# A change to a kernel

A Trainium2 kernel in Tile. Each change is traced through the code before it is run; then its result is given, and at the end why.

## The inputs

The reference program's inputs, by name, type and shape:

~~~text
x: float32 [12500, 128]
src: int32 [212500]
dst: int32 [212500]
edge_weight: float32 [212500]
L0_gnn_W1: float32 [128, 64]
L0_gnn_a_src1: float32 [64]
L0_gnn_a_dst1: float32 [64]
L0_gnn_b1: float32 [64]
L0_gnn_W2: float32 [64, 128]
L0_gnn_a_src2: float32 [128]
L0_gnn_a_dst2: float32 [128]
L0_gnn_b2: float32 [128]
L1_gnn_Wq: float32 [128, 128]
L1_gnn_bq: float32 [128]
L1_gnn_Wk: float32 [128, 128]
L1_gnn_bk: float32 [128]
L1_gnn_Wv: float32 [128, 128]
L1_gnn_bv: float32 [128]
L1_gnn_Wskip: float32 [128, 128]
L1_gnn_bskip: float32 [128]
L1_gnn_Wo: float32 [128, 128]
L1_gnn_bo: float32 [128]
L1_gnn_g1: float32 [128]
L1_gnn_b1: float32 [128]
L1_gnn_Wf1: float32 [128, 512]
L1_gnn_bf1: float32 [512]
L1_gnn_Wf2: float32 [512, 128]
L1_gnn_bf2: float32 [128]
L1_gnn_g2: float32 [128]
L1_gnn_b2: float32 [128]
L2_gnn_Wm: float32 [257, 128]
L2_gnn_bm: float32 [128]
L2_gnn_W1: float32 [256, 128]
L2_gnn_b1: float32 [128]
L2_gnn_W2: float32 [128, 128]
L2_gnn_b2: float32 [128]
~~~

## The kernel

This version passes the check below. Parts that the changes do not touch are left out, as marked.

~~~python
from contextlib import ExitStack
import concourse.bass as bass
import concourse.tile as tile
from concourse import mybir
from concourse.bass import ds
from concourse.masks import make_identity
from concourse._compat import with_exitstack
F32 = mybir.dt.float32
I32 = mybir.dt.int32
BF16 = mybir.dt.bfloat16
F8 = mybir.dt.float8e4
AF = mybir.ActivationFunctionType
# ... lines 13 to 17 left out
E = 212500
P = 128
T = (N + P - 1) // P
# ... lines 21 to 30 left out
NG = (U + GS - 1) // GS
# ... lines 32 to 42 left out
EP = max((U * (T - 1) + U + WF) * P + 1, CP * P)
GT = 7
XW = D + H
# ... lines 46 to 51 left out
def gnn_kernel(ctx, tc, a, out):
# ... lines 53 to 108 left out
    def psum(shape, tag, name):
        pool, banks = ps_now
        return pool.tile(shape, F32, tag=tag, name=name, bufs=banks[tag])
# ... lines 112 to 169 left out
    with tc.tile_pool(name="edges", bufs=1) as ep:
# ... lines 171 to 191 left out
        tail = lambda t: t[E:EP, :].rearrange("(p f) o -> p (f o)", p=1)
        SY.dma_start(tail(src_e), pad)
        SY.dma_start(tail(ew_e), pad)
# ... lines 195 to 198 left out
        SY.dma_start(tail(dst_e), pad2)
# ... lines 200 to 203 left out
        pf = psum([P, P], "mm", "pf")
# ... lines 205 to 208 left out
    with tc.If(r_unsorted > 0):
        sort_edges(tc, a, dram, psum, ident, None, src_e, ew_e, dst_e)
# ... lines 211 to 254 left out
    def chunks(out, x, on):
        o = out.rearrange("p (r b) -> p r b", b=RC)
        for b0 in range(0, RC, 4):
            n = min(4, RC - b0)
            px = psum([P, 4, P], "b", "px")
# ... lines 260 to 283 left out
    def prepared(wp):
# ... lines 285 to 296 left out
        before = dst_e[RC * P - 1:RC * P, :]
# ... lines 298 to 342 left out
        p2 = psum([P, P], "mm", "p2")
# ... lines 344 to 352 left out
        at = wp.tile([1, T], F32, name="at")
        V.scalar_tensor_tensor(at, flag, -float(2 * T), ord_, op0=ALU.mult, op1=ALU.add)
        V.tensor_scalar_add(at, at, float(2 * T - 1))
        yield
        pfl = psum([P, P], "mm", "pfl")
        PE.matmul(pfl[:, :T], ones[0:1, :], flag, start=True, stop=True)
        p3 = psum([P, P], "mm", "p3")
        PE.transpose(p3[:T, 0:1], at, ident[0:1, 0:1])
# ... lines 361 to 393 left out
    def before_gat1(dp, t0, x):
        at = slice(t0, t0 + GT)
        st = dp.tile([P, GT, V.BN_STATS_DIM], F32, name="st")
# ... lines 397 to 403 left out
        rs = RS[:, at]
# ... lines 405 to 407 left out
        V.scalar_tensor_tensor(NM[:, at], mv[:, :, 0], -1.0, rs, op0=ALU.mult, op1=ALU.mult)
        yield
        pm = psum([P, 512], "h", "pm")[:, :GT * (HID + 2)].rearrange("p (t c) -> p t c", t=GT)
        for j0, n in ((0, 4), (4, GT - 4)):
# ... lines 412 to 417 left out
            pt = psum([P, 4, P], "t", "pt")
# ... lines 419 to 430 left out
        V.tensor_copy(AM[:, at, :], pm[:, :, HID:])
        yield
        V.tensor_copy(r[:, :, HID + 1:], AM[:, at, 0:1])
# ... lines 434 to 448 left out
        gens, live, more, turn = iter(gens), [], True, 0
# ... lines 450 to 459 left out
    with tc.manual_schedule(), tc.tile_pool(name="prepared", bufs=1) as wp, \
            tc.tile_pool(name="before", bufs=3) as dp:
# ... lines 462 to 465 left out
        with tc.tile_pool(name="fold", bufs=1) as fp:
            for wx, rows_, cols, n in ((w1x, P, HID, "1"), (w2x, HID, D, "2")):
                pt = psum([P, P], "mm", "pt")
# ... lines 469 to 471 left out
                pv = psum([P, P], "mm", "pv")
                PE.matmul(pv[:rows_, :2], wt, avs[n], start=True, stop=True)
                V.tensor_copy(wx[:, cols:cols + 2], pv[:rows_, :2])
            pt = psum([P, P], "mm", "pt")
# ... lines 476 to 478 left out
            pv = psum([P, P], "mm", "pv")
            PE.matmul(pv, wt, wo, start=True, stop=True)
            V.tensor_add(wres, pv, ident)
            pv = psum([P, P], "mm", "pv")
# ... lines 483 to 490 left out
    with tc.tile_pool(name="prep", bufs=1) as pp:
        n_over = nc.values_load(NOV[0:1, 0:1], min_val=0, max_val=T)
        with tc.For_i(0, n_over) as i:
# ... lines 494 to 503 left out
            r0 = lower(pp, first, tg, P, "pa")
# ... lines 505 to 508 left out
            V.tensor_sub(dg, r1, r0)
            V.tensor_copy(ROWG[:, ds(t, 1)], r0)
            V.tensor_copy(DEGG[:, ds(t, 1)], dg)
            pt = psum([P, P], "mm", "pt")
# ... lines 513 to 520 left out
    def w_(shape, name, bufs=None):
        return work.tile(shape, F32, name=name, bufs=bufs)
    def norm(src, rs, nm):
        st = w_([P, V.BN_STATS_DIM], "st")
# ... lines 525 to 550 left out
    def transposed(src, cols=D):
        pt = psum([P, 512], "mm", "pt")
# ... lines 553 to 569 left out
    def gat_begin(t, hT, wx, c, table):
        pm = psum([P, 512], "mm", "pm")
# ... lines 572 to 604 left out
    def after_gat2(t, r, x):
# ... lines 606 to 612 left out
        pm = psum([P, 512], "mm", "pm")
# ... lines 614 to 632 left out
    def after_attn(t, r, x):
# ... lines 634 to 642 left out
        pt = psum([P, 512], "mm", "pt")
# ... lines 644 to 649 left out
        po = psum([P, 512], "mm", "po")[:, :D]
# ... lines 651 to 659 left out
        pt = psum([P, 512], "mm", "pt")
# ... lines 661 to 665 left out
        pf = psum([P, FF // P, P], "mm", "pf")
# ... lines 667 to 673 left out
        p2 = psum([P, 512], "mm", "p2")[:, :D]
# ... lines 675 to 688 left out
        pm = psum([P, 512], "mm", "pm")
# ... lines 690 to 694 left out
    def after_max(t, r, x):
        yield
        hT = yield from transposed(act_norm(t, x))
        pm = psum([P, 512], "mm", "pm")
# ... lines 699 to 708 left out
        ph = psum([P, 512], "mm", "ph")
# ... lines 710 to 715 left out
        pu = psum([P, 512], "mm", "pu")
# ... lines 717 to 740 left out
    def listed(table, c, begin, chunk, wid, ew=False, dt=F32):
        with tc.tile_pool(name="loop", bufs=1) as lp, tc.tile_pool(name="edge", bufs=1) as ed:
            acc = lp.tile([P, XW], F32, name="l_acc")
# ... lines 744 to 749 left out
            at = lp.tile([P, 1], F32, name="l_at")
# ... lines 751 to 753 left out
            st = {"acc": acc, "m": m, "s": s, "ad": adt, "q": qt, "q3": q3, "h": hr, "deg": deg, "ed": ed,
                  "res": res}
            n_over = nc.values_load(NOV[0:1, 0:1], min_val=0, max_val=T)
            with tc.For_i(0, n_over) as i:
# ... lines 758 to 760 left out
                V.tensor_copy(at, ROWG[:, ds(t, 1)])
                V.tensor_copy(deg, DEGG[:, ds(t, 1)])
                V.tensor_copy(rem, deg)
                with tc.For_i(0, n):
                    pos = lp.tile([P, K], F32, name="l_pos")
                    V.tensor_scalar(pos, jslot, at, float(E - 1), op0=ALU.add, op1=ALU.min)
# ... lines 767 to 790 left out
                    V.tensor_scalar_add(at, at, float(K))
# ... lines 792 to 794 left out
    def gat_listed(table, c):
        def begin(t, st):
            h, m, s, acc, ad, res = (st[k] for k in ("h", "m", "s", "acc", "ad", "res"))
            SY.dma_start(h[:, :c + 2], table[ds(t * P, P), :])
            V.tensor_copy(ad, AD[:, ds(t, 1)])
            V.tensor_copy(acc[:, :c], h[:, :c])
            V.memset(s[:, 0:1], 1.0)
            V.tensor_copy(m[:, 0:1], MX[:, ds(t, 1)])
            def end():
                V.tensor_copy(res[:, :c], acc[:, :c])
                V.tensor_copy(res[:, c:c + 1], s[:, 0:1])
            return end
        def chunk(g, mk, ng, st):
            m, s, acc, ad, ed = (st["m"][:, 0:1], st["s"][:, 0:1], st["acc"][:, :c], st["ad"],
# ... lines 809 to 819 left out
            ex = ed.tile([P, K], F32, name="ex")
# ... lines 821 to 830 left out
            V.scalar_tensor_tensor(acc, acc, corr, red[:, :c], op0=ALU.mult, op1=ALU.add)
        listed(table, c + 2, begin, chunk, c + 1)
    def attn_listed():
        def begin(t, st):
            SY.dma_start(st["q3"], tq[ds(t * P, P), :])
            joined(st["q"], st["q3"], D)
            V.memset(st["acc"], 0.0)
            V.memset(st["m"], -BIG)
            def end():
                V.tensor_copy(st["res"], st["acc"])
            return end
        def chunk(g, mk, ng, st):
            m, acc, q, ed = st["m"], st["acc"], st["q"], st["ed"]
# ... lines 844 to 863 left out
            a3 = acc.rearrange("p (h d) -> p h d", h=H)
            V.tensor_mul(a3, a3, corr.unsqueeze(2).to_broadcast([P, H, HV]))
            V.tensor_add(acc, acc, red)
        listed(tkv, D + XW, begin, chunk, XW)
    def plain_listed(table, c, init, ew, chunk):
        def begin(t, st):
            V.memset(st["acc"], init)
            def end():
                V.tensor_copy(st["res"][:, :D], st["acc"][:, :D])
# ... lines 873 to 876 left out
        listed(table, c, begin, whole, D + 1, ew=ew)
    def max_chunk(g, mk, ng, st):
        acc, ew, ed = st["acc"][:, :D], st["ew"], st["ed"]
        for j in range(K):
            V.scalar_tensor_tensor(g[:, j, :], st["ww"], ew[:, j:j + 1], g[:, j, :],
                                   op0=ALU.mult, op1=ALU.add)
        V.tensor_add(g, g, ng.unsqueeze(2).to_broadcast([P, K, D]))
        red = ed.tile([P, D], F32, name="red")
        V.reduce_max(red, over_slots(g), AX.X)
        V.tensor_max(acc, acc, red)
    def sum_chunk(g, mk, ng, st):
        acc, ed = st["acc"][:, :D], st["ed"]
        V.tensor_mul(g, g, mk.unsqueeze(2).to_broadcast([P, K, D]))
        red = ed.tile([P, D], F32, name="red")
        V.reduce_sum(red, over_slots(g), AX.X)
        V.tensor_add(acc, acc, red)
    def chunks_of(u):
        return min(U, CH - u * U)
    def groups_of(u):
        n = chunks_of(u)
        return [(c, min(GS, n - c)) for c in range(0, n, GS)]
    def by4(tag, name):
        return psum([P, 512], tag, name).rearrange("p (j e) -> p j e", e=P)
    def one_hot(out, pm):
        S.activation(out, pm[:, :out.shape[1], :], AF.Relu, scale=-1.0, bias=ones[:, 0:1],
                     saturate=False)
    def per_node(f, c, n):
        pm = by4("pm", "pm_st")
        PE.matmul(pm[:, :n, :].rearrange("p j e -> p (j e)"), NF, f[:, c * P:(c + n) * P],
                  start=True, stop=True)
        return pm
    def per_edge(f, c, n):
        pm = by4("pm", "pm_se")
        for j in range(n):
            PE.matmul(pm[:, j, :], f[:, (c + j) * P:(c + j + 1) * P], NF, start=True, stop=True)
        return pm
    RG = 4
    RU = RG * NG
    def last_rows(pool):
        tn_i = pool.tile([T, 1], I32, name="tn_i", bufs=1)
        V.tensor_scalar(tn_i, nid_i[:T, 0:1], -P, None, op0=ALU.mult)
        tn1 = pool.tile([T, 1], F32, name="tn1", bufs=1)
        V.tensor_copy(tn1, tn_i)
        yield
        n = 4 * P
        o1 = pool.tile([T, n], BF16, name="lo1", bufs=1)
        V.memset(o1, 1.0)
        for c0 in range(0, EW, n):
            n = min(n, EW - c0)
            rd_ = pool.tile([T, 4 * P + 1], F32, name="lrd")
            k = max(0, WB * P - c0)
            if k:
                V.memset(rd_[0:1, :k], -1.0)
            if k < n + 1:
                e0 = c0 + k - WB * P
                SY.dma_start(rd_[0:1, k:n + 1],
                             dst_e[e0:e0 + n + 1 - k, :].rearrange("(p f) o -> p (f o)", p=1))
            at1 = dst_e[(U - WB) * P + c0:(U - WB) * P + c0 + 1, :]
            SY.dma_start(rd_[1:, :n + 1],
                         bass.AP(at1.tensor, at1.offset, [[U * P, T - 1], [1, n + 1]]))
            for i in range(4):
                yield
            lst = pool.tile([T, 4 * P], F32, name="lst")[:, :n]
            V.tensor_tensor(lst, rd_[:, 1:n + 1], rd_[:, :n], ALU.not_equal)
            yield
            dl = pool.tile([T, 4 * P], F32, name="ldl")[:, :n]
            V.tensor_scalar(dl, rd_[:, :n], tn1, FAR, op0=ALU.add, op1=ALU.min)
            yield
            V.tensor_scalar(dl, dl, -1.0, -FAR, op0=ALU.max, op1=ALU.add)
            yield
            V.tensor_tensor(dl, dl, lst, ALU.mult)
            yield
            V.tensor_scalar_add(dl, dl, FAR)
            yield
            xb = pool.tile([T, 4 * P], BF16, name="lxb")[:, :n]
            S.copy(xb, dl)
            hi, lo = yield from square(pool, dl, [T, n], f"lq{n}")
            for k, y in enumerate((o1[:, :n], o1[:, :n], xb, hi, lo)):
                SY.dma_start(last_d[:, k, c0:c0 + n], y)
            yield
# ... lines 957 to 968 stand in the diff
            yield
        def x_load(self, t):
            if self.source is not None:
                self.x[t] = features(self.source, t, self.width)
            yield
        def gather(self, u, i):
            c, n = groups_of(u)[i]
            g = self.pool.tile([P, GS, self.wid], self.dt, name="g", bufs=self.bufs)
            for j in range(n):
                k = u * U + c + j
                GP.indirect_dma_start(
                    out=g[:, j, :], out_offset=None, in_=self.table,
                    in_offset=bass.IndirectOffsetOnAxis(ap=IDX[:, k:k + 1], axis=0))
            self.gs[u, i] = g
            yield
        def one_hots(self, u, name):
            return self.pool.tile([P, VW, P], F8, name=name)
        def node_hots(self, u):
            st = self.one_hots(u, "st")
            SY.dma_start(st.rearrange("p w n -> p (w n)"), st_d[u])
            return st
        def tile_load(self, t):
            if self.made:
                se = self.se[t] = self.one_hots(t, "se")
                SY.dma_start(se.rearrange("p w n -> p (w n)"), se_d[t])
            else:
                f = self.fa[t] = self.pool.tile([5, EW], BF16, name="fa")
                SY.dma_start(f, self.feats[t])
            yield
        def batches(self, t):
            ws = [w for w in range(VW) if 0 <= t * U + w - WB < CH]
            return [ws[i:i + 4] for i in range(0, len(ws), 4)]
# ... lines 1001 to 1008 stand in the diff
            elif b == 0:
                self.se[t] = self.one_hots(t, "se")
                if t in (0, T - 1):
                    V.memset(self.se[t], 0.0)
            if not self.made:
                pm = per_edge(self.fa[t], ws[0], len(ws))
            yield
            if not self.whole:
                se = self.se[t][:, at, :]
            if self.made:
                S.copy(se, self.se[t][:, at, :])
            else:
                one_hot(se, pm)
            if not self.whole and b == n - 1:
                SY.dma_start(se_d[t], self.se[t].rearrange("p w n -> p (w n)"))
            yield
            for j, w in enumerate(ws):
                x, i = self.rhs[t * U + w - WB]
                m = x.shape[2]
                PE.matmul(acc[:, :m], se[:, j, :], x[:, i, :], start=(b == 0 and j == 0),
# ... lines 1029 to 1035 stand in the diff
            r = yield from self.result(t, acc)
            yield
            yield from post(t, r, self.x.pop(t, None))
        def listed_too(self, t, r):
            w = self.wids
            V.copy_predicated(r[:, :w], FLAG[:, t:t + 1].to_broadcast([P, w]), self.gt[:, :w])
        def summed(self, acc, w):
            r = self.pool.tile([P, XW], F32, name="r")
            if self.whole:
                S.copy(r[:, :w], acc[:, :w])
                yield
            else:
                r3 = self.pool.tile([P, 2, XW], F32, name="r3")
                S.copy(r3[:, :, :w], acc[:, w:3 * w].rearrange("p (i c) -> p i c", i=2))
                yield
                V.tensor_add(r[:, :w], acc[:, :w], r3[:, 0, :w])
                V.tensor_add(r[:, :w], r[:, :w], r3[:, 1, :w])
            return r
    def edge_pass(name, table, wid, dt, wids, work_of, post, extra=()):
        nonlocal ps_now
        w = work_of
        with tc.tile_pool(name=name, bufs=2) as pool, \
                tc.tile_pool(name="ps_" + name, bufs=1, space=PSUM) as pp, tc.manual_schedule():
            ps_now, w.pool, w.table, w.wid, w.dt, w.wids = (pp, w.banks), pool, table, wid, dt, wids
            cal = {}
            def at(r, rank, g):
                cal.setdefault(r, []).append((rank, g))
# ... lines 1063 to 1079 stand in the diff
                at(rt + RU - 4, 1, w.ends(u, post))
            for g in extra:
                at(0, 1, g(pool))
            live, r = [], min(cal)
            while live or cal:
                live += cal.pop(r, [])
                live.sort(key=lambda g: g[0])
                live = [g for g in live if next(g[1], live) is not live]
                r += 1
    def nodes_of(pool, u):
        f = pool.tile([5, EW], BF16, name="fe", bufs=2)
        SY.dma_start(f[:, :U * P], feat_d[u, :, WB * P:(WB + U) * P])
        if u > 0:
            SY.dma_start(f[:, U * P:(U + WF) * P], feat_d[u - 1, :, (WB + U) * P:])
        if u + 1 < T:
            SY.dma_start(f[:, (U + WF) * P:], feat_d[u + 1, :, :WB * P])
        return f
    def spread(u, f, sts, c, n, each):
        todo = [(u, c, c, n)]
        if u > 0 and c < WF:
            todo.append((u - 1, c, U + c, min(n, WF - c)))
        lo = max(c, U - WB)
        if u + 1 < T and lo < c + n:
            todo.append((u + 1, lo, U + WF + lo - (U - WB), c + n - lo))
        pm = {}
        lag = 0 if f is None else 2
        for i in range(len(todo) + lag):
            if i >= lag:
                t, c0, at, m = todo[i - lag]
                for j in range(m):
                    each(c0 + j, t, sts[:, at + j, :], i == lag and j == 0,
                         i == len(todo) + lag - 1 and j == m - 1)
            if lag and 1 <= i <= len(todo):
                _, _, at, m = todo[i - 1]
                one_hot(sts[:, at:at + m, :], pm[i - 1])
            if lag and i < len(todo):
                pm[i] = per_node(f, todo[i][2], todo[i][3])
            if lag or i == len(todo) - 1:
                yield
    def edges_of(pool, u, k, h):
        g = -(-U // k)
        n = pool.tile([g * h, (k + 2) * P + 1], BF16, name="n0")
        d = first_d[0, u * U * P:u * U * P + 1]
        SY.dma_start(n, bass.AP(d.tensor, d.offset,
                                [[k * P, g], [0, h], [1, (k + 2) * P + 1]]))
        return n
    def logits(pool, k, h, u):
        g = -(-U // k)
        lg = pool.tile([P, k, g + 2, h], F32, name="lg", bufs=4)
        n = chunks_of(u)
        if n < U:
            V.memset(lg, 0.0)
        else:
            for c in range(U, g * k + 1):
                V.memset(lg[:, c % k, 1 + c // k, :], 0.0)
        if u == 0:
            V.memset(lg[:, k - 1, 0, :], 0.0)
        return lg
    def neighbours(lgs, u, k):
        lg = lgs[u]
        if u > 0:
            S.copy(lg[:, k - 1, 0, :], lgs[u - 1][:, (U - 1) % k, 1 + (U - 1) // k, :])
        if u + 1 < T:
            S.copy(lg[:, U % k, 1 + U // k, :], lgs[u + 1][:, 0, 1, :])
    def node_max(pool, lg, n0, k, h, pb):
        g = -(-U // k)
        r, w = g * h, (k + 2) * P
        fw = pool.tile([r, w], F32, name="fw")
        todo = None
        def forward():
            s0, n, lt = todo
            V.tensor_tensor_scan(fw[:, s0 * P:(s0 + n) * P], n0[:, s0 * P:(s0 + n) * P],
                                 lt[:r, :n, :].rearrange("p j e -> p (j e)"),
                                 fw[:, s0 * P - 1:s0 * P] if s0 else 0.0,
                                 op0=ALU.add, op1=ALU.max)
        for s0 in range(0, k + 2, 4):
            n = min(4, k + 2 - s0)
            if todo:
                forward()
            lt = by4("pm", "lt")
            for s in range(s0, s0 + n):
                g0 = (s - 1) // k + 1
                PE.transpose(lt[:r, s - s0, :],
                             lg[:, (s - 1) % k, g0:g0 + g, :].rearrange("p g h -> p (g h)"), ident)
            todo = s0, n, lt
            yield
        forward()
        yield
        bw = pool.tile([r, w - P], F32, name="bw")
        V.tensor_tensor_scan(bw[:, ::-1], n0[:, P + 1:w + 1][:, ::-1], fw[:, P:][:, ::-1], 0.0,
                             op0=ALU.add, op1=ALU.max)
        yield
        pb = pb[:, :k * r].rearrange("p (s r) -> p s r", s=k)
        for s in range(k):
            PE.transpose(pb[:, s, :], bw[:, s * P:(s + 1) * P], ident[:r, :r])
        yield
        return pb.rearrange("p s (g h) -> p s g h", g=g)
    def split_in_place(out, x, w):
        a, b, c = (out[..., i * w:(i + 1) * w] for i in range(3))
        S.copy(a, x)
        yield
        V.tensor_tensor(x, x, a, ALU.subtract)
        S.copy(b, x)
        yield
        V.tensor_tensor(c, x, b, ALU.subtract)
    class gat(Pass):
        chain_at, e2_at, tile_at = RU + 5, range(RU + 13, 2 * RU + 1, 2), 2 * RU
        def __init__(self, c, source=None):
# ... lines 1188 to 1193 stand in the diff
        def load(self, u):
            if self.made:
                self.f[u] = None
                self.st[u] = self.node_hots(u)
            else:
                self.f[u] = nodes_of(self.pool, u)
            yield
        def load2(self, u):
            self.n0[u] = edges_of(self.pool, u, 1, 1)
            yield
        def e1(self, u, i):
            pool, c = self.pool, self.c
            if i == 0:
                self.lg[u] = logits(pool, 1, 1, u)
                self.ex = psum([P, 512], "ex", "ex")
                if not self.made:
                    self.st[u] = self.one_hots(u, "st")
                    if u in (0, T - 1):
                        V.memset(self.st[u], 0.0)
            lg, ex = self.lg[u], self.ex
            last = chunks_of(u) - 1
            c0, n = groups_of(u)[i]
            def each(k, t, st, first, stop):
                PE.matmul(ex[:, 6 * k:6 * k + 6], st,
                          ADX[:, t, :, :].rearrange("p s v -> p (s v)"),
                          start=(first and c0 == 0), stop=(stop and c0 + n - 1 == last))
            yield from spread(u, self.f[u], self.st[u], c0, n, each)
            S.copy(lg[:, 0, 1 + c0:1 + c0 + n, :], self.gs[u, i][:, :n, c + 1:c + 2])
            if c0 + n - 1 == last:
                if not self.made:
                    SY.dma_start(st_d[u], self.st[u].rearrange("p w n -> p (w n)"))
                am = self.am[u] = pool.tile([P, U, 2], F32, name="am", bufs=3)
                n = last + 1
                V.tensor_reduce(am[:, :n, :],
                                ex[:, :6 * n].rearrange("p (c s v) -> p c v s", s=3, v=2),
                                AX.X, ALU.add)
            yield
        def chain(self, u):
            pool, c = self.pool, self.c
            n = chunks_of(u)
            am, lg = self.am[u], self.lg[u]
            neighbours(self.lg, u, 1)
            yield
            ps_ = psum([P, 512], "ex", "pbx")
            pb = yield from node_max(pool, lg, self.n0[u], 1, 1, ps_)
            ml = pool.tile([P, 2, U], F32, name="ml")
            V.tensor_tensor(ml[:, 0, :n], am[:, :n, 0], pb[:, 0, :n, 0], ALU.add)
            V.tensor_tensor(ml[:, 1, :n], am[:, :n, 0], lg[:, 0, 1:1 + n, 0], ALU.add)
            V.scalar_tensor_tensor(ml[:, :, :n], ml[:, :, :n], 0.2, ml[:, :, :n],
                                   op0=ALU.mult, op1=ALU.max)
            V.tensor_max(ml[:, 0, :n], ml[:, 0, :n], am[:, :n, 1])
            d = pool.tile([P, 2, U], F32, name="d")
            V.tensor_tensor(d[:, 0, :n], ml[:, 1, :n], ml[:, 0, :n], ALU.subtract)
            V.tensor_tensor(d[:, 1, :n], am[:, :n, 1], ml[:, 0, :n], ALU.subtract)
            p = self.p[u] = ps_[:, 256:256 + 2 * U].rearrange("p (i c) -> p i c", i=2)
            S.activation(p[:, :, :n], d[:, :, :n], AF.Exp)
            yield
            lo = self.lo[u] = pool.tile([P, U, 2], F32, name="lo")
            fi = FIRST[:, u * U:u * U + n]
            V.tensor_mul(lo[:, :n, 0], p[:, 1, :n], fi)
            S.copy(lo[:, :n, 1], fi)
            yield
        def e2(self, u, i):
            pool, c, w = self.pool, self.c, self.w
            c0, m = groups_of(u)[i]
            if self.whole:
                xs = pool.tile([P, GS, w], F32, name="xf", bufs=14)
                x = xs[:, :m, :]
            else:
                x = psum([P, 512], "x", "x")[:, :m * w].rearrange("p (j c) -> p j c", c=w)
            V.tensor_mul(x[:, :, :c + 1], self.gs[u, i][:, :m, :c + 1],
                         self.p[u][:, 0, c0:c0 + m].unsqueeze(2).to_broadcast([P, m, c + 1]))
            if self.whole:
                S.copy(x[:, :, c + 1:], self.lo[u][:, c0:c0 + m, :])
            else:
                yield
                S.copy(x[:, :, c + 1:], self.lo[u][:, c0:c0 + m, :])
                xs = pool.tile([P, GS, 3 * w], BF16, name="xs", bufs=12)
                yield from split_in_place(xs[:, :m, :], x, w)
            for j in range(m):
                self.rhs[u * U + c0 + j] = xs, j
            yield
        def tile_load(self, t):
            yield from super().tile_load(t)
            hs = self.hs[t] = self.pool.tile([P, self.c + 2], F32, name="hs_", bufs=3)
            SY.dma_start(hs, self.table[rows(t), :])
            yield
        def result(self, t, acc):
            pool, c, w = self.pool, self.c, self.w
            r = yield from self.summed(acc, w)
            corr = pool.tile([P, 1], F32, name="corr")
            V.tensor_sub(corr, r[:, c + 1:c + 2], r[:, c + 2:c + 3])
            V.tensor_scalar_add(corr, corr, 1.0)
            V.scalar_tensor_tensor(r[:, :c + 1], self.hs[t][:, :c + 1], corr, r[:, :c + 1],
                                   op0=ALU.mult, op1=ALU.add)
            self.listed_too(t, r)
            return r
    class attn(Pass):
# ... lines 1292 to 1297 stand in the diff
            self.lg, self.q, self.p = {}, {}, {}
        def load(self, u):
            self.st[u] = self.node_hots(u)
            for t in (u, u + 1):
                if t < T and t not in self.q:
                    self.q[t] = self.pool.tile([P, 3 * D], BF16, name="q", bufs=5)
                    SY.dma_start(self.q[t], tq[rows(t), :])
            yield
        def load2(self, u):
            self.n0[u] = edges_of(self.pool, u, 3, H)
            yield
        def e1(self, u, i):
            pool = self.pool
            if i == 0:
                self.lg[u] = logits(pool, 3, H, u)
            lg = self.lg[u]
            c0, n = groups_of(u)[i]
            qe = []
            def each(k, t, st, first, stop):
                if first:
                    qe.append(by4("qe", "qe"))
                for s in range(3):
                    PE.matmul(qe[0][:, k - c0, :], st, self.q[t][:, s * D:(s + 1) * D],
                              start=(first and s == 0), stop=(stop and s == 2))
            yield from spread(u, None, self.st[u], c0, n, each)
            k = self.gs[u, i][:, :n, 0:D]
            V.tensor_mul(k, qe[0][:, :n, :], k)
            V.reduce_sum(lg[:, :n, 1 + i, :], k.rearrange("p k (h d) -> p k h d", h=H), AX.X)
            yield
        def chain(self, u):
            pool = self.pool
            lg = self.lg[u]
            neighbours(self.lg, u, 3)
            yield
            ps_ = psum([P, 512], "ex", "pbx")
            pb = yield from node_max(pool, lg, self.n0[u], 3, H, ps_)
            g = -(-U // 3)
            d = pool.tile([P, 3, g, H], F32, name="d")
            V.tensor_tensor(d, lg[:, :, 1:g + 1, :], pb, ALU.subtract)
            p = self.p[u] = ps_[:, 256:256 + 3 * g * H].rearrange("p (g s h) -> p g s h", s=3, h=H)
            S.activation(p, d.rearrange("p s g h -> p g s h"), AF.Exp)
            yield
        def e2(self, u, i):
            pool = self.pool
            c0, m = groups_of(u)[i]
            v = self.gs[u, i][:, :m, D:].rearrange("p k (h d) -> p k h d", h=H)
            pi = self.p[u][:, i, :m, :].unsqueeze(3).to_broadcast([P, m, H, HV])
            xs = pool.tile([P, GS, XW], F32, name="xf", bufs=14)
            V.tensor_mul(xs[:, :m, :].rearrange("p k (h d) -> p k h d", h=H), v, pi)
            for j in range(m):
                self.rhs[u * U + c0 + j] = xs, j
            yield
        def result(self, t, acc):
            r = yield from self.summed(acc, XW)
            self.listed_too(t, r)
# ... lines 1353 to 1359 stand in the diff
            self.prev, self.w, self.fm = 0.0, {}, {}
        def load(self, u):
            pool = self.pool
            e0, n = u * U * P, chunks_of(u) * P
            w = self.w[u] = pool.tile([9, U * P], BF16, name="w", bufs=3)
            for i in range(3):
                SY.dma_start(w[3 * i:3 * i + 3, :n], ewf_d[:, e0:e0 + n])
            n0 = self.n0[u] = pool.tile([P, U * P], BF16, name="n0", bufs=3)
            SY.dma_start(n0[:, :n], first_d[0, P + e0:P + e0 + n].partition_broadcast(P))
            yield
        def e1(self, u, i):
            pool = self.pool
            c0, m = groups_of(u)[i]
            cols = slice(c0 * P, (c0 + m) * P)
            g = self.gs[u, i]
            pg = psum([P, 512], "pg", "pg")[:, :m * P]
            for j in range(m):
                PE.matmul(pg[:, j * P:(j + 1) * P], g[:, j, :], ident, is_transpose=True,
                          start=(j == 0), stop=False)
            PE.matmul(pg, WW, self.w[u][:, cols], start=False, stop=True)
            yield
            fm = pool.tile([P, GS, P], F32, name="fm", bufs=4)
            V.tensor_tensor_scan(fm[:, :m, :].rearrange("p j e -> p (j e)"), self.n0[u][:, cols],
                                 pg, self.prev, op0=ALU.add, op1=ALU.max)
            self.prev = fm[:, m - 1, P - 1:P]
            yield
            pt = by4("x", "pt_f")
            for j in range(m):
                PE.transpose(pt[:, j, :], fm[:, j, :], ident)
            yield
            ft = pool.tile([P, GS, D + 1], F32, name="xf", bufs=12)
            V.memset(ft[:, :, D:], 1.0)
            S.copy(ft[:, :m, :D], pt[:, :m, :])
            for j in range(m):
                self.rhs[u * U + c0 + j] = ft, j
            yield
        def result(self, t, acc):
            r = yield from self.summed(acc, D + 1)
            self.listed_too(t, r)
# ... lines 1399 to 1405 stand in the diff
        def e1(self, u, i):
            c0, m = groups_of(u)[i]
            for j in range(m):
                self.rhs[u * U + c0 + j] = self.gs[u, i], j
            yield
    gat_listed(t1, HID)
    edge_pass("gat1", t1, HID + 2, F32, HID + 1, gat(HID), after_gat1, [last_rows])
    gat_listed(t2, D)
    edge_pass("gat2", t2, D + 2, F32, D + 1, gat(D, a["x"]), after_gat2)
    attn_listed()
    edge_pass("attn", tkv, D + XW, F32, XW, attn(), after_attn)
    with tc.tile_pool(name="wwp", bufs=1) as wp:
        ww = wp.tile([P, D], F32, name="ww")
        SY.dma_start(ww, a["L2_gnn_Wm"][2 * D, :].partition_broadcast(P))
        def with_ww(g, mk, ng, st):
            st["ww"] = ww
            max_chunk(g, mk, ng, st)
        plain_listed(ts_, D, -BIG, True, with_ww)
    edge_pass("max", ts_, D, F32, D + 1, maximum(), after_max)
    plain_listed(th, D + 1, 0.0, False, sum_chunk)
    edge_pass("sum", th, D + 1, F32, D + 1, total(), after_sum)
def sort_edges(tc, a, dram, psum, ident, tri, src_e, ew_e, dst_e):
    nc = tc.nc
    V, S, G, PE, SY = nc.vector, nc.scalar, nc.gpsimd, nc.tensor, nc.sync
    B = SP_
    cnt_d = dram.tile([NP, 1], F32, name="cnt_d")
    start_d = dram.tile([NP, 1], F32, name="start_d")
    rank_d = dram.tile([E, 1], F32, name="rank_d")
    def at(ix):
        return bass.IndirectOffsetOnAxis(ap=ix[:, 0:1], axis=0)
    def col(ap, e, n):
        return ap[ds(e, n)].rearrange("(p o) -> p o", o=1)
    with tc.tile_pool(name="sort", bufs=1) as sp:
        low = sp.tile([B, B], F32, name="low")
        V.memset(low, 1.0)
        G.affine_select(out=low, in_=low, compare_op=ALU.is_gt, fill=0.0, base=0,
                        pattern=[[-1, B]], channel_multiplier=1)
        zero = sp.tile([P, T], F32, name="zero")
        V.memset(zero, 0.0)
        SY.dma_start(cnt_d.rearrange("(p t) o -> p (t o)", p=P), zero)
        with tc.For_i(0, E, B) as e:
            dc = sp.tile([B, 1], I32, name="dc")
            SY.dma_start(dc, col(a["dst"], e, B))
            dr = sp.tile([B, B], I32, name="dr")
            SY.dma_start(dr, a["dst"][ds(e, B)].partition_broadcast(B))
            dcf = sp.tile([B, 1], F32, name="dcf")
            V.tensor_copy(dcf, dc)
            same = sp.tile([B, B], F32, name="same")
            V.tensor_scalar(same, dr, dcf, None, op0=ALU.is_equal)
            tot = sp.tile([B, 1], F32, name="tot")
            V.reduce_sum(tot, same, AX.X)
            V.tensor_mul(same, same, low)
            rk = sp.tile([B, 1], F32, name="rk")
            V.reduce_sum(rk, same, AX.X)
            c0 = sp.tile([B, 1], F32, name="c0")
            G.indirect_dma_start(out=c0, out_offset=None, in_=cnt_d, in_offset=at(dc))
            last = sp.tile([B, 1], F32, name="last")
            V.scalar_tensor_tensor(last, rk, 1.0, tot, op0=ALU.add, op1=ALU.is_lt)
            V.scalar_tensor_tensor(last, last, float(NP), dcf, op0=ALU.mult, op1=ALU.add)
            to = sp.tile([B, 1], I32, name="to")
            V.tensor_copy(to, last)
            V.tensor_add(rk, rk, c0)
            V.tensor_add(tot, tot, c0)
            SY.dma_start(rank_d[ds(e, B), :], rk)
            G.indirect_dma_start(out=cnt_d, out_offset=at(to), in_=tot, in_offset=None,
                                 bounds_check=NP - 1, oob_is_err=False)
        cnt = sp.tile([P, T], F32, name="cnt")
        SY.dma_start(cnt, cnt_d.rearrange("(p t) o -> p (t o)", p=P))
        run = sp.tile([P, T], F32, name="run")
        V.tensor_tensor_scan(run, cnt, zero, 0.0, op0=ALU.add, op1=ALU.add)
        pt = psum([P, P], "mm", "pt")
        PE.transpose(pt[:1, :], run[:, T - 1:T], ident)
        tots = sp.tile([1, P], F32, name="tots")
        V.tensor_copy(tots, pt[:1, :])
        zrow = sp.tile([1, P], F32, name="zrow")
        V.memset(zrow, 0.0)
        runs = sp.tile([1, P], F32, name="runs")
        V.tensor_tensor_scan(runs, tots, zrow, 0.0, op0=ALU.add, op1=ALU.add)
        V.tensor_sub(runs, runs, tots)
        pb = psum([P, P], "mm", "pb")
# ... lines 1486 to 1491 left out
        with tc.For_i(0, E, B) as e:
# ... lines 1493 to 1501 left out
            G.indirect_dma_start(out=s0, out_offset=None, in_=start_d, in_offset=at(dc))
# ... lines 1503 to 1508 left out
            for dst, val in ((dst_e, dcf), (src_e, scf), (ew_e, wc)):
                G.indirect_dma_start(out=dst, out_offset=at(to), in_=val, in_offset=None,
# ... lines 1511 to 1536 left out
~~~

## The check

Each version is built for the chip and then run in the instruction-level simulator with its race detector on. The run must end, and the outputs must be finite and agree with the reference within bounds. A version can fail by a data race, a semaphore race, a deadlock, NaN or inf, wrong values, a read of memory that it has not written, or a refusal by the build. The simulator fills memory that was never written with NaN and refuses most reads of bytes that still belong to an earlier tile. Tile gives a tile its slot at its first write; tiles of one tag take their slots in the order in which the code first writes them, while other ready work may be reordered; a deadlock over slots is found when the kernel is built. The race detector takes semaphore waits and drains, with what follows from them, as order. Queue order serves between TensorE's matmuls and transposes, except in the row-tile case below; on another engine it does not order a compute instruction's write after an earlier compute instruction's read, whatever the distance. It also counts as data races, when nothing orders them, two engines on one PSUM bank and 32-partition quadrant, reads included; two matmuls from different row tiles of one tiling mode into one bank and quadrant; and two Pool instructions in which different Q7 cores both read or both write the same 16 partitions, the cores being counted from each operand's start partition. A wait on an engine's compute instruction covers its earlier compute instructions. Most reads of SBUF or PSUM bytes last written under another tensor's name are refused, padding included.

## Change 1, to the kernel above

~~~diff
--- before.py
+++ after.py
@@ -957,12 +957,13 @@
     class Pass:
         feats, bufs = feat_d, 18
         chain_at, e2_at, tile_at = None, None, None
+        tail = 0, 0, 0
         banks = {}
         source, width = None, D
         made, whole = True, True
         def __init__(self):
             self.rhs, self.gs, self.f, self.fa, self.x, self.n0 = {}, {}, {}, {}, {}, {}
-            self.st, self.se = {}, {}
+            self.st, self.se, self.acc = {}, {}, {}
         def load(self, u):
             yield
         def load2(self, u):
@@ -1001,8 +1002,8 @@
         def batch(self, t, b, n):
             ws = self.batches(t)[b]
             if b == 0:
-                self.acc = psum([P, 512], "acc", "acc")
-            acc = self.acc
+                self.acc[t] = psum([P, 512], "acc", "acc")
+            acc = self.acc[t]
             at = slice(ws[0], ws[-1] + 1)
             if self.whole:
                 se = self.pool.tile([P, 4, P], F32, name="sef", bufs=3)[:, :len(ws), :]
@@ -1029,7 +1030,7 @@
                           stop=(b == n - 1 and j == len(ws) - 1))
             yield
         def ends(self, t, post):
-            acc = self.acc
+            acc = self.acc.pop(t)
             gt = self.pool.tile([P, XW], F32, name="gt")
             SY.dma_start(gt[:, :self.wids], gen_d[rows(t), :self.wids])
             self.gt = gt
@@ -1063,17 +1064,19 @@
             for u in range(T):
                 r0 = u * RU
                 at(r0 - RU, 0, w.load(u))
-                at(r0 + RU - 4, 0, w.load2(u))
+                at(r0 + RU - 4 - w.tail[0] * (u == T - 1), 0, w.load2(u))
                 for i, _ in enumerate(groups_of(u)):
                     at(r0 - RU + i * RG, 0, w.gather(u, i))
                     at(r0 + i * RG, 5, w.e1(u, i))
                     if w.e2_at is not None:
-                        at(r0 + w.e2_at[i], 4, w.e2(u, i))
+                        at(r0 + w.e2_at[i] - w.tail[0] * (u == T - 1), 4, w.e2(u, i))
                 if w.chain_at is not None:
-                    at(r0 + w.chain_at, 3, w.chain(u))
+                    at(r0 + w.chain_at - w.tail[0] * (u == T - 1), 3, w.chain(u))
                 n = len(w.batches(u))
                 rt = r0 + w.tile_at
-                at(rt - RU, 0, w.tile_load(u))
+                loads = rt - RU
+                rt -= w.tail[1] * (u == T - 2) + w.tail[2] * (u == T - 1)
+                at(min(loads, rt + RU - 9 - 3 * (n - 1) - 2), 0, w.tile_load(u))
                 at(rt, 0, w.x_load(u))
                 for b in range(n):
                     at(rt + RU - 9 - 3 * (n - 1 - b), 2, w.batch(u, b, n))
@@ -1188,6 +1191,7 @@
             super().__init__()
             self.c, self.w, self.source, self.made = c, c + 3, source, source is not None
             self.whole = self.made
+            self.tail = (15, 11, 32) if self.made else (13, 7, 16)
             self.banks = {"pm": 2, "acc": 2, "ex": 2, "mm": 2} if self.made else \
                 {"pm": 2, "x": 2, "acc": 1, "ex": 2, "mm": 1}
             self.lg, self.am, self.p, self.lo, self.hs = {}, {}, {}, {}, {}
@@ -1292,6 +1296,7 @@
         bufs, source, width = 17, x2d, 2 * D
         chain_at, tile_at = RU + 7, 2 * RU + 2
         e2_at = [RU + 15 + r for r in (0, 2, 4, 6, 7, 11)]
+        tail = 17, 11, 31
         banks = {"pm": 1, "acc": 2, "ex": 1, "qe": 2, "mm": 2}
         def __init__(self):
             super().__init__()
@@ -1353,7 +1358,7 @@
             return r
     class maximum(Pass):
         feats, bufs, source, made = last_d, 20, xd, False
-        tile_at = 12
+        tile_at, tail = 12, (0, 0, 8)
         banks = {"pm": 1, "x": 2, "acc": 1, "pg": 2, "mm": 2}
         def __init__(self):
             super().__init__()
@@ -1399,7 +1404,7 @@
             return r
     class total(maximum):
         bufs, made = 24, True
-        tile_at = 10
+        tile_at, tail = 10, (0, 0, 0)
         banks = {"acc": 2, "mm": 2}
         def load(self, u):
             yield
~~~

### Trace

1. The hunks, in order.
- `tail = 0, 0, 0` is a new class attribute of `Pass`, and `self.acc` becomes a dict.
- `batch` stores `self.acc[t] = psum([P, 512], "acc", "acc")`, PSUM tag "acc".
- `ends` pops `self.acc[t]`.
- `edge_pass` subtracts `w.tail[0]` from the rounds of `load2`, `e2` and `chain` for u = T-1. It subtracts `w.tail[1]` and `w.tail[2]` from `rt` for T-2 and T-1, and `tile_load` goes to a `min`. This moves the tiles those generators touch, among them "ex", "pm", "x", "acc", "mm", `n0`, `xs`, `se`, `hs_`.
- `gat` gets (15, 11, 32) if made, else (13, 7, 16); `attn` 17, 11, 31; `maximum` (0, 0, 8); `total` zeros.

2. Numbers. `range(RU + 13, 2 * RU + 1, 2)` and the six entries of attn's `e2_at` must both serve `groups_of(u)`. With `RU = RG * NG`, NG = 6 gives RU = 24 and six entries in each. NG = 5 would leave the range with four entries and NG = 7 would outrun attn's list. Attn indexes `lg[:, :n, 1 + i, :]` with k = 3, so GS = 3 and U is 16 to 18. E = 212500 needs about 1661 chunks. N is left out; 17 chunks and T = 98 fit, with 17 chunks in unit 96 and 12 (four groups) in unit 97. Rounds below count from r0 of unit 97.

3. Is the dict sound? `batch` with b == 0 writes the key before any other batch of that t, and `ends` starts at rt+20 while the last batch's matmuls are at rt+17. Each pop finds its own tile, so overlapping tiles no longer share the attribute. Closed.

4. gat1, unit 97. `e1(97,3)` starts at 12: per_node at 12, one_hot 13, matmuls 14, `S.copy(lg...)` and `am` at 15. `chain` is at 29-13 = 16, so `lg` and `am` are written first in program order. Chain steps: neighbours 16, `lt` 17, `forward` 18, `bw` 19, `pb` 20, `p` 21, `lo` 22. `e2` starts at 24, after `p` and `lo`. Tag "ex" has 2 banks: pbx(96) is held by e2(96) until 23, and ex(97) is released by the reduce at 15, so pbx(97) has a bank at round 20. Closed.

5. gat1 "x" has 2 banks. e2(96,4) runs 21 to 24, e2(96,5) 23 to 26, and e2(97,0) starts at 24. In round 24 the sort is stable, so (96,4) finishes its last read of x before (97,0) first writes a third tile. Closed.

6. gat1 "acc" has 1 bank. ends(95) reads acc at 20 and 21 (`S.copy(r3...)`, then `V.tensor_add`). Tile 96 has rt = 24-7 = 17 and its last batch is at 32. With five batches, batch 0 starts at 20 and its first matmul is at 22, one round after the release. With six batches it would be at 19. The batch count depends on VW, whose line is left out; five batches fit exactly. Tile 97's first matmul is at 40 and ends(96) releases acc by 38. No fault shown.

7. gat2. `chain(97)` is at 29-15 = 14 and e1(97,3) ends at 13. "ex" has 2 banks, so pbx(97) takes the bank ex(97) leaves at 13. `e2(97)` runs at 22, 24, 26, 28 and sets `rhs` in the same round. Tile 97 has rt = 16, batches at 22, 25, 28, 31 and matmuls at 24, 27, 30, 33. With WB at 1 or 2 the needed groups are set at least one round before. `se(97)` loads at 20, after se(95)'s last read at 16. Closed for these tiles.

8. `self.gt` is still one attribute. In gat2, ends(96) sets it at 33 and uses it at 34, and ends(97) sets it at 36. In attn these are 35, 36 and 39. No overwrite. The posts of 96 and 97 overlap on "mm" and on work tiles whose lines are left out; nothing is claimed there.

9. attn, unit 97. `chain` is at 24+7-17 = 14 and e1(97,3) writes `lg` at 13, so the data order holds. Steps: neighbours 14, first `lt` 15, `forward` and second `lt` 16, `forward` 17, `bw` 18, `PE.transpose(pb[:, s, :], ...)` 19, then at 20 `V.tensor_tensor(d, lg[:, :, 1:g + 1, :], pb, ALU.subtract)` and the Exp into `p`.

10. Which bank does pbx(97) get? attn's `banks` has `"ex": 1`, unchanged, and attn's `e1` uses "qe", so only `pbx` uses the tag. `p = self.p[u] = ps_[:, 256:256 + 3 * g * H]` lies in that same tile. pbx(96) therefore lives until the last `V.tensor_mul(xs..., v, pi)` of unit 96. Those e2(96,i) start at -24 + (39, 41, 43, 45, 46, 50) = 15, 17, 19, 21, 22, 26.

11. A middle trip for comparison: an ordinary unit writes pb at 36 in its own rounds, and its predecessor's last e2 is at 50-24 = 26, ten rounds earlier. With a shift of 17 the write is at 19, before e2(96,3), e2(96,4) and e2(96,5) have been emitted.

12. Can the queues still get through? The PE transpose of round 19 needs the single "ex" bank, so it needs the reads of p(96) at rounds 21, 22 and 26, all on VectorE. VectorE's round-20 instruction, `V.tensor_tensor(d, ..., pb, ...)`, needs that PE transpose and stands before those reads. The pass runs under `tc.manual_schedule()`, where the round order is the issue order, and the Trainium skill's PSUM page says VectorE's queue is strict FIFO. So PE waits for e2(96,3..5), these stand behind `d` of unit 97, and `d` waits for PE: a cycle.

13. Could unit 96 lack those groups? With 17 chunks it has all six; three groups after round 20 are enough, and any one of i = 3, 4, 5 closes the cycle. Could `p` be elsewhere? No copy to SBUF is printed. Only reordering within VectorE would break the cycle, and the manual order speaks against it.

14. The other shifted passes. `maximum` moves only tile 97 by 8 and has no "ex" bank. `total` does not move.

15. Weighing. gat1 and gat2 close on printed lines, with gat1's "acc" tight. In attn the shift of 17 asks for the one "ex" bank while unit 96 still reads its `p` from it, and VectorE blocks behind the new unit. This holds on every schedule that keeps the round order, and the build should find it as a slot cycle. The forecast is a deadlock.

Verdict before the run: it deadlocks (chance of passing: 13 in 100).

### Result

The version deadlocked.

~~~text
DeadlockException: Deadlock detected!
Tile pbx_84061 (needed by I-84108, InstMatmult from kernel.py::1177) is waiting for a slot of tag 'ex' of pool 'ps_attn' (bufs=1); all of that tag's slots are held by pbx_83972.
If the tiles on a line above must be live at the same time, raise bufs= for their tag or give some of them another tag.
  line 1538, in kernel: with tile.TileContext(nc) as tc:
~~~

## Trying a fix

Steps 10 to 12 found it: pbx_84061 is unit 97's tile, needed by its `pb` transpose (I-84108), and pbx_83972 is unit 96's, holding the one "ex" bank of `ps_attn`. A repair needs the transpose after round 26, so shift at most 9; tiles must follow.

~~~diff
--- before.py
+++ after.py
@@ -1297,5 +1297,5 @@
         chain_at, tile_at = RU + 7, 2 * RU + 2
         e2_at = [RU + 15 + r for r in (0, 2, 4, 6, 7, 11)]
-        tail = 17, 11, 31
+        tail = 9, 3, 23
         banks = {"pm": 1, "acc": 2, "ex": 1, "qe": 2, "mm": 2}
         def __init__(self):
~~~

`chain(97)` starts at 22 and writes `pb` at 27, after e2(96,5) at 26. The e2 rounds become 30 to 36; lowering all three numbers by 8 keeps every `rhs` entry as far ahead of its matmul. The "acc" tiles of 96 and 97 fit two banks, and "xf" reuses groups finished by 19. The posts of 96 and 97 remain four rounds apart on two "mm" banks, through left-out lines; that is the main risk. Chance of passing: 77 in 100.

The patched version passed the check.

The run confirms that 9, 3, 23 passes the check; it was not run on a chip. The patch cures the fault and gives up eight rounds of attn's advance. "A repair needs the transpose after round 26" and "at most 9" are too strict by step 12's rule: a shift of 10 puts the transpose in round 26 and the subtract at 27, behind the read at 26; no run tried it. The last unit's "30 to 36" rests on step 2's guess at N. No second place shows.

## Why change 1 failed

What decides is the order on VectorE: no instruction that waits for the new single-bank tile may stand before the last read of the old one. The manual round order and the strict FIFO that the Trainium skill's PSUM page gives make this a cycle. Before the change the subtract came at 37, eleven rounds after the read at 26; with the patch it comes at 28.

On a chip. The build stops while the instructions are being ordered, so no program exists and nothing reaches a chip.

On a chip. The build stops while the instructions are being ordered, so no program exists and nothing reaches a chip.

The trace in hindsight. The forecast was right. Steps 10 and 12 decided it. The message confirms two `pbx` tiles on one slot and the waiting matmul, without naming the units.

Step 11's list is short by one: `e2(96,2)` at 19 has rank 4, behind the chain's rank 3, so it too follows the transpose; the cycle does not need it.

Step 2's T = 98 and 17 chunks are a guess, since N is left out. Step 6 rests on the unprinted VW, and step 8 leaves the posts open. The patched version keeps gat's tails and passes, which settles both for the check; it does not give N, and attn's posts ran there eight rounds later.

To carry over. When a change moves one unit's stage earlier in a manually ordered schedule, compare, for each tag of limited slots, the round of its first write with the last read of the tile whose slot it takes; with one slot that is the previous tile of the tag. Count the rank within a round, and look for an instruction on the reader's own queue that waits on the new tile.
